# A change to a kernel

A Trainium2 kernel in Tile. Each change is traced through the code before it is run; then its result is given, and at the end why.

## The inputs

From the reference program:

~~~python
kernel_name = 'mk_macaron_d1_jaxref_r8_0da64a'
_drawn_inputs = setup_inputs
def setup_inputs(seed: int=0):
    np.random.seed(seed)
    _w = jnp.asarray
    def _L0_attn_setup():
        import jax, jax.numpy as jnp
        import numpy as np
        BATCH, SEQ, D_EMBED, N_HEADS, D_HEAD = (1, 256, 128, 16, 64)
        MASK_VAL = 10000000000.0
        key = jax.random.key(seed)
        ks = jax.random.split(key, 5)
        s = 1.0 / np.sqrt(D_EMBED).astype(np.float32)
        return {'x': jax.random.normal(ks[0], (BATCH, SEQ, D_EMBED), jnp.float32), 'W_Q': jax.random.normal(ks[1], (N_HEADS, D_HEAD, D_EMBED), jnp.float32) * s, 'W_K': jax.random.normal(ks[2], (N_HEADS, D_HEAD, D_EMBED), jnp.float32) * s, 'W_V': jax.random.normal(ks[3], (N_HEADS, D_HEAD, D_EMBED), jnp.float32) * s, 'W_O': jax.random.normal(ks[4], (N_HEADS, D_EMBED, D_HEAD), jnp.float32) * s}
    _L0_attn_in = _L0_attn_setup()
    def _L0_ffn_setup():
        import jax, jax.numpy as jnp
        import numpy as np
        NEG_INF = jnp.float32(-1000000000.0)
        def _router(x, Wr, br, top_k=2):
            logits = jnp.einsum('bsd,de->bse', x, Wr) + br
            _, top_idx = jax.lax.top_k(logits, top_k)
            num_experts = logits.shape[-1]
            mask = jnp.any(top_idx[..., None] == jnp.arange(num_experts), axis=-2)
            sparse_logits = jnp.where(mask, logits, NEG_INF)
            weights = jax.nn.softmax(sparse_logits, axis=-1)
            return (weights, top_idx, mask)
        key = jax.random.key(seed)
        ks = jax.random.split(key, 8)
        B, S, D, E, H = (4, 256, 128, 8, 512)
        sd = 1.0 / np.sqrt(D)
        sh = 1.0 / np.sqrt(H)
        x = jax.random.normal(ks[0], (B, S, D), dtype=jnp.float32)
        Wr = jax.random.normal(ks[1], (D, E), dtype=jnp.float32) * sd
        br = jnp.zeros((E,), dtype=jnp.float32)
        W1 = jax.random.normal(ks[2], (E, D, H), dtype=jnp.float32) * sd
        b1 = jnp.zeros((E, H), dtype=jnp.float32)
        W2 = jax.random.normal(ks[3], (E, H, D), dtype=jnp.float32) * sh
        b2 = jnp.zeros((E, D), dtype=jnp.float32)
        return {'x': x, 'Wr': Wr, 'br': br, 'W1': W1, 'b1': b1, 'W2': W2, 'b2': b2}
    _L0_ffn_in = _L0_ffn_setup()
    _d = {'L0_attn_x': _L0_attn_in['x'], 'L0_attn_W_Q': _L0_attn_in['W_Q'], 'L0_attn_W_K': _L0_attn_in['W_K'], 'L0_attn_W_V': _L0_attn_in['W_V'], 'L0_attn_W_O': _L0_attn_in['W_O'], 'L0_ffn_Wr': _L0_ffn_in['Wr'], 'L0_ffn_br': _L0_ffn_in['br'], 'L0_ffn_W1': _L0_ffn_in['W1'], 'L0_ffn_b1': _L0_ffn_in['b1'], 'L0_ffn_W2': _L0_ffn_in['W2'], 'L0_ffn_b2': _L0_ffn_in['b2']}
    _x0 = _d['L0_attn_x']
    _d['L0_attn_x'] = jax.random.normal(jax.random.fold_in(jax.random.key(seed), 1), (8, 512, 128), dtype=_x0.dtype)
    del _x0
    return _d
def setup_inputs(seed=0):
    import zlib
    import numpy as np
    out = dict(_drawn_inputs(seed))
    spreads = {'L0_ffn_br': (0.0, 0.1), 'L0_ffn_b1': (0.0, 0.1), 'L0_ffn_b2': (0.0, 0.1)}
    factors = {}
    for name, (base, spread) in spreads.items():
        noise = np.random.default_rng([zlib.crc32(name.encode()), seed]).standard_normal(out[name].shape)
        drawn = base * np.exp(spread * noise) if base else spread * noise
        out[name] = jnp.asarray(drawn.astype(out[name].dtype))
    for name, factor in factors.items():
        out[name] = (out[name] * factor).astype(out[name].dtype)
    return out
~~~

## The kernel

This version passes the check below. Parts that the changes do not touch are left out, as marked.

~~~python
from contextlib import ExitStack, contextmanager, nullcontext
import concourse.bass as bass
import concourse.tile as tile
from concourse import bass_isa, mybir
from concourse._compat import with_exitstack
F32 = mybir.dt.float32
F16 = mybir.dt.float16
BF = mybir.dt.bfloat16
I32 = mybir.dt.int32
AF = mybir.ActivationFunctionType
ALU = mybir.AluOpType
AX = mybir.AxisListType
PSUM = bass.MemoryType.PSUM
DRAM = bass.MemoryType.DRAM
NB, SEQ, D = 8, 512, 128
NH, DH = 16, 64
NE, HID = 8, 512
TS = SEQ // 128
WCOLS = 4 * HID
# ... lines 20 to 23 left out
FIRST, LAST = 0, NB - 1
# ... lines 25 to 28 left out
def drain(steps):
    for _ in steps:
        pass
class Kernel:
    def __init__(self, ctx, tc, a):
        self.ctx, self.tc, self.nc, self.a = ctx, tc, tc.nc, a
        self.groups = 0
        self.wdma = []
        self.pool_gate = None
        self.queued = {}
    def pool(self, name, bufs, **kw):
        return self.ctx.enter_context(self.tc.tile_pool(name=name, bufs=bufs, **kw))
    def constants(self):
# ... lines 42 to 47 stand in the diff
        nc.gpsimd.memset(maskf, 0.0)
        nc.gpsimd.affine_select(
            out=maskf, in_=maskf, pattern=[[-1, 128]], compare_op=ALU.is_ge,
            fill=-(2.0 ** 100), base=0, channel_multiplier=1,
        )
        self.mask = c.tile([128, 512], BF, name="mask")
# ... lines 54 to 61 left out
        self.lowb = c.tile([128, 128], BF, name="lowb")
        nc.vector.tensor_copy(self.lowb, low)
        self.onesb = c.tile([128, 128], BF, name="onesb")
        nc.vector.memset(self.onesb, 1.0)
        self.center = c.tile([128, 128], F32, name="center")
# ... lines 67 to 71 left out
        self.onesp = c.tile([1, 128], F32, name="onesp")
# ... lines 73 to 86 left out
        self.jf = c.tile([24, 64], F32, name="jf")
        nc.vector.tensor_copy(self.jf, ji)
        pi = c.tile([24, 1], I32, name="pi")
        nc.gpsimd.iota(pi, pattern=[[0, 1]], base=0, channel_multiplier=1)
        self.later = c.tile([24, 2], F32, name="later")
        for k in range(2):
            nc.vector.tensor_scalar(
                self.later[:, k : k + 1], pi, float(NE * (k + 1)), -1.0, ALU.is_ge, ALU.mult
            )
# ... lines 96 to 101 stand in the diff
        nc.vector.tensor_scalar(
            self.pick, self.jf[:, 0:NE], self.pf, 1.0 / D, ALU.is_equal, ALU.mult
        )
    def warm_up(self):
        ps = self.mtile([128, 2 * D], "ps_0")
        for _ in range(20):
            self.nc.tensor.matmul(ps, lhsT=self.zero[:, 0:D], rhs=self.zero, start=True, stop=True)
    def pools(self):
        self.small = self.pool("small", 4)
        self.mid = self.pool("mid", 2)
        self.xp = self.pool("x", 5)
        self.rowp = self.pool("rows", 7)
        self.pm = self.pool("pm", 2, space=PSUM)
        self.psS = self.pool("psS", 2, space=PSUM)
        self.psH = self.pool("psH", 1, space=PSUM)
        self.psZ = self.pool("psZ", 2, space=PSUM)
        self.pyf = self.pool("pyf", 1, space=PSUM)
        self.routep = self.pool("routep", 1)
        self.top = self.pool("top", 1)
        self.bx = self.pool("bx", 2)
# ... lines 122 to 128 stand in the diff
        self.A = self.c.tile([128, 2, NH, D], F16, name="A")
        self.wv = self.c.tile([128, 2, NH * DH], F16, name="wvs")
        self.wo = self.c.tile([128, 2, 8, D], F16, name="wos")
        self.room = {
            k: self.dram.tile([max(8 * len(p) + NE - 1 for p in v) * 128, 2 * D], F16, name="xs" + k)
            for k, v in ROOM.items()
        }
    def mtile(self, shape, name):
        return self.pm.tile(shape, F32, name=name, tag="m")
    def rtile(self, shape, name):
        if self.wide:
            return self.mtile(shape, name)
        return self.psH.tile(shape, F32, name=name, tag="h")
    def all_max(self, cols, name):
        ar = self.c.tile([128, cols.shape[1]], F32, name=name + "ar")
        self.nc.gpsimd.partition_all_reduce(ar, cols, 128, bass_isa.ReduceOp.max)
        return ar
    def powers(self, m, p, r):
        nc = self.nc
        nc.vector.tensor_scalar(m, m, 2.0 ** -100, None, ALU.max)
        nc.vector.tensor_scalar(
            p.bitcast(I32), m.bitcast(I32), 0x7F800000, None, ALU.bitwise_and
        )
        nc.vector.reciprocal(r, p)
    def split(self, hi, lo, w, scale):
        nc = self.nc
        nc.scalar.activation(hi, w, AF.Copy, scale=scale)
        nc.vector.scalar_tensor_tensor(lo, w, scale, hi, ALU.mult, ALU.subtract)
    def load_x(self, b, again=False):
        t = self.xp.tile([128, TS, D], F32, name="x")
        src = self.x2d[b] if again else self.a["x"][b].rearrange("(t p) d -> p t d", p=128)
        self.nc.sync.dma_start(out=t, in_=src)
        self.x[b] = t
    def load_weights(self, st):
        nc, a = self.nc, self.a
        w = {}
        w["wr"] = st.tile([128, NE], F32, name="wr")
        w["br"] = st.tile([1, NE], F32, name="br")
        w["b1"] = st.tile([3 * NE, HID], F32, name="b1")
        w["b2"] = st.tile([3 * NE, D], F32, name="b2")
        nc.sync.dma_start(out=w["wr"], in_=a["Wr"])
        nc.sync.dma_start(out=w["br"], in_=a["br"])
        nc.sync.dma_start(out=w["b1"], in_=a["b1"].unsqueeze(0).to_broadcast([3, NE, HID]))
# ... lines 172 to 186 stand in the diff
        w["wq"] = st.tile([DH, NH, D], F32, name="wq")
        w["wk"] = st.tile([DH, NH, D], F32, name="wk")
        nc.sync.dma_start(out=w["wq"], in_=a["WQ"].rearrange("a h e -> h a e"))
        nc.sync.dma_start(out=w["wk"], in_=a["WK"].rearrange("a h e -> h a e"))
    def load_last_weights(self, st, w):
        nc, a = self.nc, self.a
        w["wv"] = st.tile([128, NH * DH], F32, name="wv", tag="w10")
        w["wo"] = st.tile([128, 8, D], F32, name="wo", tag="w11")
        nc.sync.dma_start(out=w["wv"], in_=a["WV"])
        nc.sync.dma_start(out=w["wo"], in_=a["WO"].rearrange("(g p) e -> p g e", p=128))
    def maximum(self, out, src):
        self.nc.vector.tensor_reduce(out, src, AX.X, ALU.max, apply_absolute_value=True)
    def third(self, k, parts, w):
        nc = self.nc
        nc.scalar.copy(parts, w)
        if k < 2:
            nc.vector.scalar_tensor_tensor(
                w, parts, self.later[:, k : k + 1], w, ALU.mult, ALU.add
# ... lines 205 to 314 stand in the diff
                h = 4 * g + j
                nc.tensor.matmul(
# ... lines 317 to 327 stand in the diff
        r = c.tile([128, 3], F32, name="r_a")
        self.powers(ar[:, 0:3], p, r)
        self.rho = c.tile([128, 1], F32, name="rho")
# ... lines 331 to 338 left out
        nc.vector.tensor_scalar(self.u_a, p[:, 2:3], 2.0 ** -8, rr, ALU.mult, ALU.mult)
        nc.vector.tensor_scalar(self.u_a, self.u_a, rr, None, ALU.mult)
        self.u_o = c.tile([128, 1], F32, name="u_o")
# ... lines 342 to 352 stand in the diff
        with self.tc.high_priority(offset=1500) if self.urgent else nullcontext():
            st = self.small.tile([128, n, 6], F32, name=f"bst{n}", bufs=3 if n == TS else 1)
            mv = self.small.tile([128, n, 2], F32, name=f"bmv{n}", bufs=3 if n == TS else 1)
            for i, b in enumerate(seqs):
                for t in range(TS):
                    nc.vector.bn_stats(st[:, TS * i + t, :], self.x[b][:, t, :])
            for t in range(n):
                nc.vector.bn_aggr(mv[:, t, :], st[:, t, :])
            v, r, t2 = (
                self.small.tile([128, n], F32, name=f"{k}{n}", bufs=3 if n == TS else 1)
                for k in ("lnv", "lnr", "lnt")
            )
            g = nc.vector if self.early else g
            g.tensor_scalar(v, mv[:, :, 1], EPS, None, ALU.add)
            g.tensor_scalar(
                r.bitcast(I32), v.bitcast(I32), -0.5, float(0x5F3759DF), ALU.mult, ALU.add
            )
            for _ in range(3):
                g.tensor_tensor(t2, r, r, ALU.mult)
                g.tensor_tensor(t2, t2, v, ALU.mult)
                g.tensor_scalar(t2, t2, -0.5, 1.5, ALU.mult, ALU.add)
                g.tensor_tensor(r, r, t2, ALU.mult)
            if shift:
                g.tensor_tensor(t2, v, r, ALU.mult)
                g.tensor_tensor(mv[:, :, 0], mv[:, :, 0], t2, ALU.subtract)
                g.tensor_scalar(r, r, 4.0, None, ALU.mult)
            else:
                g.tensor_tensor(r, r, self.rho.to_broadcast([128, n]), ALU.mult)
        return {
            b: (mv[:, TS * i : TS * i + TS, 0:1], r[:, TS * i : TS * i + TS])
            for i, b in enumerate(seqs)
        }
    def norm(self, b, st):
        nc, x, g = self.nc, self.x[b], self.nc.gpsimd
        mean, r = st[b]
        with self.tc.high_priority(offset=1500) if self.urgent else nullcontext():
            xn = self.mid.tile([128, TS, D], F32, name="xn")
# ... lines 390 to 400 left out
    def enter(self, piece, i, b, st=None):
        nc = self.nc
        xn = self.norm(b, st or self.stats([b], shift=True))
        rows = self.rowp.tile([128, TS, 2, D], F16, name="rows")
        piece["rows"].append(rows)
        nc.scalar.copy(rows[:, :, 0, :], xn)
        e = nc.vector if self.early else nc.gpsimd
        e.tensor_tensor(rows[:, :, 1, :], xn, rows[:, :, 0, :], ALU.subtract)
        xt = self.mid.tile([128, TS, 2, D], F16, name="xrt", bufs=3)
        self.last_enter = nc.sync.dma_start_transpose(
            xt.rearrange("p t l d -> p (t l) d"), rows.rearrange("p t l d -> p (t l d)")
        ).ins
        piece["xrt", i] = xt
    def logits(self, piece, i, b):
        nc, xt = self.nc, piece["xrt", i]
        ps = self.rtile([128, TS, NE], "ps_r")
        for t in range(TS):
            for k, (wl, xl) in enumerate(((0, 0), (1, 0), (0, 1))):
                nc.tensor.matmul(
                    ps[:, t, :], lhsT=xt[:, t, xl, :], rhs=self.wr[:, wl, :],
                    start=(k == 0), stop=(k == 2),
                )
        nc.vector.tensor_scalar(
            piece["logits"][:, TS * i : TS * i + TS, :], ps, self.u_r, None, ALU.mult
        )
    def open_piece(self, seqs, name):
        T = TS * len(seqs)
        nblk = 2 * T + NE - 1
        lp = self.routep
        piece = {
            "seqs": seqs, "T": T, "nblk": nblk, "rows": [], "name": name,
            "logits": lp.tile([128, T, NE], F32, name="lg" + name),
# ... lines 433 to 435 left out
            "sel": lp.tile([3 * NE, nblk], BF, name="sel" + name),
# ... lines 437 to 441 left out
    def clear(self, k, first, last):
        r = self.room[k][first * 128 : last * 128, :].rearrange("(p r) c -> p r c", p=128)
        self.nc.sync.dma_start(
            out=r, in_=self.zero.unsqueeze(1).to_broadcast([128, last - first, 2 * D])
        )
    def behind(self, ins):
        return nullcontext() if ins is None else self.tc.issue_after(ins)
    def top_two(self, L, T):
        nc, tp = self.nc, self.top
        shape = [128, T, NE]
        r8 = self.r8.unsqueeze(1).to_broadcast(shape)
        m = [tp.tile([128, T], F32, name=f"tm{k}") for k in range(2)]
        oh = [tp.tile(shape, F32, name=f"oh{k}") for k in range(2)]
        v = tp.tile(shape, F32, name="tv")
        iv = tp.tile([128, T], F32, name="ti")
        src = L
        for k in range(2):
            nc.vector.tensor_reduce(m[k], src, AX.X, ALU.max)
            nc.vector.tensor_tensor(v, src, m[k].unsqueeze(2).to_broadcast(shape), ALU.is_equal)
            nc.vector.tensor_tensor(v, v, r8, ALU.mult)
            nc.vector.tensor_reduce(iv, v, AX.X, ALU.max)
            nc.vector.tensor_tensor(oh[k], r8, iv.unsqueeze(2).to_broadcast(shape), ALU.is_equal)
            if k == 0:
# ... lines 465 to 471 stand in the diff
        ex = tp.tile([128, 3, T], F32, name="ex")
        nc.vector.tensor_tensor(ex[:, 0, :], m[0], mm, ALU.subtract)
        nc.vector.tensor_tensor(ex[:, 1, :], m[1], mm, ALU.subtract)
        nc.vector.tensor_scalar(ex[:, 2, :], mm, -1.0, NEG, ALU.mult, ALU.add)
        nc.scalar.activation(ex, ex, AF.Exp)
        den = tp.tile([128, T], F32, name="tden")
# ... lines 478 to 498 stand in the diff
            pool, tag = ((self.psS, "s"), (self.psZ, "z"))[n // 2 % 2]
            hps = pool.tile([128, 512], F32, name="hps", tag=tag)
            for k, (wl, xl) in enumerate(PAIRS):
                nc.tensor.matmul(
                    hps, lhsT=w[:, wl * 512 + q * 128 : wl * 512 + q * 128 + 128],
                    rhs=xt[:, :, xl, :], start=(k == 0), stop=(k == 2),
                )
            h = self.bh.tile([128, 2, 512], F16, name="h")
            nc.scalar.activation(h[:, 0, :], hps, AF.Relu)
            nc.vector.scalar_tensor_tensor(
                h[:, 1, :], hps, 0.0, h[:, 0, :], ALU.max, ALU.subtract
            )
            return h
        count = 4 * NE
        h = {n: first(n) for n in range(2)}
        for n in range(count):
            if n + 2 < count:
                h[n + 2] = first(n + 2)
            e, q = divmod(n, 4)
            w = weights(e)
            if q == 0:
# ... lines 520 to 526 stand in the diff
            for t in range(TS):
                for k, (wl, hl) in enumerate(PAIRS):
                    c = 1024 + wl * 512 + q * 128
                    nc.tensor.matmul(
                        y[:, t, :], lhsT=h[n][:, hl, t * 128 : t * 128 + 128],
                        rhs=w[:, c : c + 128], start=False, stop=(q == 3 and k == 2 and t == TS - 1),
# ... lines 533 to 552 stand in the diff
                    i, before.name,
                    mybir.DependencyInfo(
                        mybir.DependencyClass.NoSync, mybir.DependencyReason.DATA
                    ),
                    reason="in_order",
                )
            self.queued[i.engine] = i
    def dispatch(self, piece):
        nc, tc = self.nc, self.tc
        T, nblk, L = piece["T"], piece["nblk"], piece["logits"]
        tp = self.top
        shape = [128, T, NE]
        m, oh, r8 = self.top_two(L, T)
        M = tp.tile([128, T + 1, NE], BF, name="tM")
        nc.vector.tensor_tensor(M[:, 0:T, :], oh[0], oh[1], ALU.add)
        nc.vector.memset(M[:, T, :], 0.0)
        yield
        ps = self.rtile([128, T + 1, NE], "ps_k")
        nc.tensor.matmul(ps, lhsT=self.lowb, rhs=M, start=True, stop=False)
# ... lines 572 to 581 left out
        wide = nb.unsqueeze(1).to_broadcast([128, NE, NE])
# ... lines 583 to 585 left out
        v = tp.tile(shape, F32, name="tv")
        R = tp.tile(shape, F32, name="tl2")
        nc.vector.tensor_tensor(R, ps[:, 0:T, :], base.unsqueeze(1).to_broadcast(shape), ALU.add)
        pf = tp.tile([128, T, 2], F32, name="pf")
        for k in range(2):
            nc.vector.tensor_tensor(v, oh[k], R, ALU.mult)
            nc.vector.tensor_reduce(pf[:, :, k], v, AX.X, ALU.add)
        nc.vector.tensor_copy(piece["pos"], pf)
        ti = tp.tile([128, NE, NE], F32, name="ttri2")
        nc.vector.tensor_tensor(ti, self.tri, wide, ALU.mult)
        incl = tp.tile([128, NE], F32, name="incl")
        nc.vector.tensor_reduce(incl, ti, AX.X, ALU.add)
        K = 3 * NE
        ge = tp.tile([K, nblk, NE], BF, name="ge")
        nc.vector.tensor_tensor(
            ge, self.jf[:, 0:nblk].unsqueeze(2).to_broadcast([K, nblk, NE]),
            incl[0:K, :].unsqueeze(1).to_broadcast([K, nblk, NE]), ALU.is_ge,
        )
        ef = tp.tile([K, nblk], F32, name="ef")
# ... lines 605 to 612 stand in the diff
        yield from self.dispatch(piece)
        yield
        group = f"scatter{self.groups}"
        self.groups += 1
        for t in range(T):
            for k in range(2):
                ins = nc.gpsimd.indirect_dma_start(
# ... lines 620 to 624 left out
                ins = ins.ins
                tc.declare_no_dep(ins, group=group, reason="the rows written are distinct")
                tc.add_to_no_dep_group(group, ins)
            yield
    def fetch(self, piece, j):
# ... lines 630 to 646 left out
        wt = self.bw.tile([128, WCOLS], F16, name="wt")
        ins = nc.sync.dma_start(
# ... lines 649 to 656 left out
        wt, xt, c = piece["wt", j], piece["xt", j // 4], j % 4 * 128
        hps = (self.psS if self.wide else self.psH).tile(
            [128, 4, 128], F32, name="hps", tag="s" if self.wide else "h"
        )
# ... lines 661 to 674 left out
    def blocks(self, piece):
        nc = self.nc
        nblk = piece["nblk"]
        drain(piece["send"])
# ... lines 679 to 711 left out
    def combine(self, piece, i, b, t):
        nc, x = self.nc, self.x[b]
        drain(piece["work"])
# ... lines 715 to 749 left out
        self.tp = self.pool("tp", 3)
    def attn_in(self, b):
        nc = self.nc
        xn = self.norm(b, self.stats([b], shift=False))
        rows = self.mid.tile([128, 2, TS, D], F16, name="arow")
        nc.scalar.copy(rows[:, 0], xn)
        e = nc.vector if self.early else nc.gpsimd
        last = e.tensor_tensor(rows[:, 1], xn, rows[:, 0], ALU.subtract)
        xt = self.ap.tile([128, 2, SEQ], F16, name="axt")
        nc.sync.dma_start_transpose(
            xt.rearrange("p l (t d) -> p (l t) d", d=128), rows.rearrange("p l t d -> p (l t d)")
        )
        return {"b": b, "xt": xt, "last": last.ins}
# ... lines 763 to 770 left out
        ps = self.mtile([128, 512], "ps_v")
# ... lines 772 to 777 left out
        ps = ps.rearrange("p (h d) -> p h d", d=DH)
# ... lines 779 to 782 left out
        ps = self.mtile([128, 512], "ps_y")
# ... lines 784 to 799 left out
        ps = self.psS.tile([128, 512], F32, name="ps_s", tag="s")
# ... lines 801 to 870 left out
    def attn_out(self, s, i):
        nc, b = self.nc, s["b"]
        ps = self.mtile([128, D], "ps_o")
        n = 0
        for half in range(2):
            for c in range(4):
                for wl, zl in PAIRS:
                    nc.tensor.matmul(
                        ps, lhsT=s["zT", half][:, i, zl * 4 + c, :],
# ... lines 880 to 884 left out
        nc.vector.scalar_tensor_tensor(
            x[:, i, :], ps, self.u_o, x[:, i, :], ALU.mult, ALU.add
# ... lines 887 to 889 left out
    def run(self):
        nc = self.nc
        self.early = True
        self.wide = True
# ... lines 894 to 896 left out
        p1 = [self.open_piece(s, f"a{i}") for i, s in enumerate(FFN1)]
        p2 = [self.open_piece(s, f"b{i}") for i, s in enumerate(FFN2)]
        where1 = {b: (p, i) for p in p1 for i, b in enumerate(p["seqs"])}
        where2 = {b: (p, i) for p in p2 for i, b in enumerate(p["seqs"])}
        where2[LAST] = None
# ... lines 902 to 942 stand in the diff
        for h in range(2):
            self.project(seqs[0], h)
        self.early = False
        self.wide = False
        N = NB * 8
        events, paced = [], []
        def at(t, f, *args):
            events.append((t, f, args))
        def pace(gen, units, t0, t1):
            paced.append([gen, units, t0, t1, 0])
        def tick(t):
            events.sort(key=lambda e: e[0])
            while events and events[0][0] <= t:
                _, f, args = events.pop(0)
# ... lines 957 to 971 left out
        def enter(p, i, b):
            with self.behind(self.pool_gate):
                self.enter(p, i, b)
# ... lines 975 to 1037 left out
        for i, b in enumerate(p2[2]["seqs"]):
            drain(self.finish(p2[2], i, b))
        for t in range(TS):
            self.attn_out(seqs[LAST], t)
        self.early = True
        ends["rows"].clear()
        self.enter(ends, 0, LAST)
        self.logits(ends, 0, LAST)
        wts = {}
        def fetched(e):
            if e not in wts:
                wts[e] = self.bw.tile([128, WCOLS], F16, name="wt")
                with self.behind(self.wdma[-1]):
                    nc.sync.dma_start(out=wts[e], in_=self.wd[e])
            return wts[e]
# ... lines 1053 to 1059 stand in the diff
        nc.sync.dma_start(
            out=self.a["out"][LAST].rearrange("(t p) d -> p t d", p=128), in_=self.x[LAST]
        )
@with_exitstack
def macaron(ctx: ExitStack, tc: tile.TileContext, a):
    Kernel(ctx, tc, a).run()
def kernel(**inputs):
    import numpy as np
    import concourse.bacc as bacc
    from concourse.bass_utils import run_bass_kernel_spmd
    i = {k: np.asarray(v) for k, v in inputs.items()}
    host = {
# ... lines 1072 to 1074 left out
        "WV": i["L0_attn_W_V"].reshape(NH * DH, D).T,
# ... lines 1076 to 1095 left out
~~~

## The check

Each version is built for the chip and then run in the instruction-level simulator with its race detector on. The run must end, and the outputs must be finite and agree with the reference within bounds. A version can fail by a data race, a semaphore race, a deadlock, NaN or inf, wrong values, a read of memory that it has not written, or a refusal by the build. The simulator fills memory that was never written with NaN and refuses most reads of bytes that still belong to an earlier tile. Tile gives a tile its slot at its first write; tiles of one tag take their slots in the order in which the code first writes them, while other ready work may be reordered; a deadlock over slots is found when the kernel is built.

## Change 1, to the kernel above

~~~diff
--- before.py
+++ after.py
@@ -42,6 +42,9 @@
         nc = self.nc
         c = self.pool("const", 1)
         self.c = c
+        self.lift = c.tile([128, 2], F32, name="lift")
+        nc.vector.memset(self.lift[:, 0:1], 2.0 ** 3)
+        nc.vector.memset(self.lift[:, 1:2], 2.0 ** 12)
         self.zero = c.tile([128, 2 * D], F16, name="zero")
         nc.vector.memset(self.zero, 0.0)
         maskf = c.tile([128, 128], F32, name="maskf")
@@ -96,6 +99,14 @@
         nc.vector.tensor_scalar(pi, pi, NE - 1, None, ALU.bitwise_and)
         self.pf = c.tile([24, 1], F32, name="pf")
         nc.vector.tensor_copy(self.pf, pi)
+        nc.vector.tensor_scalar(pi, pi, NE - 2, None, ALU.bitwise_and)
+        pe = c.tile([24, 1], F32, name="pe")
+        nc.vector.tensor_copy(pe, pi)
+        self.pair = c.tile([24, NE // 2], F32, name="pair")
+        nc.vector.tensor_scalar(
+            self.pair, self.jf[:, 0:NE].rearrange("p (g k) -> p g k", k=2)[:, :, 0], pe, None,
+            ALU.is_equal,
+        )
         self.one_hot = c.tile([3 * NE, NE], BF, name="one_hot")
         nc.vector.tensor_scalar(self.one_hot, self.jf[:, 0:NE], self.pf, None, ALU.is_equal)
         self.pick = c.tile([3 * NE, NE], BF, name="pick")
@@ -122,7 +133,7 @@
         self.bw = self.pool("bw", 5)
         self.bh = self.pool("bh", 4)
         self.by = self.pool("by", 2)
-        self.gp = self.pool("gp", 4)
+        self.gp = self.pool("gp", 3)
         self.dram = self.pool("dram", 1, space=DRAM)
         self.x = {}
         self.x2d = self.dram.tile([NB, 128, TS, D], F32, name="x2d")
@@ -172,15 +183,13 @@
         nc.sync.dma_start(out=w["b2"], in_=a["b2"].unsqueeze(0).to_broadcast([3, NE, D]))
         w["w1"] = [st.tile([128, 2, HID], F32, name=f"w1{g}", tag=f"w1{g}") for g in range(4)]
         w["w2"] = [st.tile([128, 2, 4, D], F32, name=f"w2{g}") for g in range(4)]
-        for g in range(4):
-            e = slice(2 * g, 2 * g + 2)
-            nc.sync.dma_start(out=w["w1"][g], in_=a["W1"][e].rearrange("e d h -> d e h"))
-        self.load_w2(w, 0)
+        self.load_pair(w, 0)
         return w
-    def load_w2(self, w, g):
-        self.nc.sync.dma_start(
-            out=w["w2"][g],
-            in_=self.a["W2"][2 * g : 2 * g + 2].rearrange("e (q p) d -> p e q d", p=128),
+    def load_pair(self, w, g):
+        nc, a, e = self.nc, self.a, slice(2 * g, 2 * g + 2)
+        nc.sync.dma_start(out=w["w1"][g], in_=a["W1"][e].rearrange("e d h -> d e h"))
+        nc.sync.dma_start(
+            out=w["w2"][g], in_=a["W2"][e].rearrange("e (q p) d -> p e q d", p=128)
         )
     def load_more_weights(self, st, w):
         nc, a = self.nc, self.a
@@ -205,110 +214,101 @@
             )
     def bound(self, out, junk, w):
         return self.nc.scalar.activation(junk, w, AF.Abs, accum_out=out).ins
-    def scale(self, cols, name, lift, p, s):
-        nc = self.nc
-        ar = self.all_max(cols, name)
-        m = self.c.tile([128, 1], F32, name=name + "m")
-        nc.vector.tensor_reduce(m, ar, AX.X, ALU.max)
-        self.powers(m, p, s)
-        nc.vector.tensor_scalar(s, s, lift, None, ALU.mult)
-    def weights(self, st, w, ends):
+    def first_steps(self, st, w, ends):
         nc, c = self.nc, self.c
         self.wd = self.dram.tile([NE, 128, WCOLS], F16, name="wd")
-        wst = [st.tile([128, 2, WCOLS], F16, name=f"wst{g}") for g in range(4)]
-        mx = st.tile([128, 9], F32, name="mx")
-        mxr = st.tile([128, 1], F32, name="mxr")
-        s = c.tile([128, 3], F32, name="s_f")
-        p = c.tile([128, 3], F32, name="p_f")
-        b1 = st.tile([3 * NE, HID], BF, name="b1s")
+        w["st"] = [st.tile([128, 2, WCOLS], F16, name=f"wst{g}") for g in range(4)]
+        w["b1s"] = st.tile([3 * NE, HID], BF, name="b1s")
+        w["b1m"] = st.tile([128, 1], F32, name="b1m")
+        w["hot"] = [c.tile([3 * NE, 2], BF, name=f"hot{g}") for g in range(4)]
         self.b2 = c.tile([3 * NE, D], BF, name="b2s")
-        b2 = st.tile([3 * NE, D], BF, name="b2p")
-        self.wr = c.tile([128, 2, NE], F16, name="wrs")
-        self.u_r = c.tile([128, 1], F32, name="u_r")
-        nc.vector.memset(mx[:, 4:5], 0.0)
-        self.maximum(mx[0:NE, 4:5], w["b1"][0:NE])
-        self.third(0, b1, w["b1"])
+        self.u_y = c.tile([128, 4], F32, name="u_y")
+        s_y = c.tile([128, 4], F32, name="s_y")
+        w["sy"] = s_y
+        nc.vector.memset(w["b1m"], 0.0)
+        self.maximum(w["b1m"][0:NE, :], w["b1"][0:NE])
+        self.third(0, w["b1s"], w["b1"])
         self.enter(ends, 0, FIRST)
         for g in range(1, 4):
-            self.load_w2(w, g)
-        nc.vector.tensor_scalar(mx[0:NE, 4:5], mx[0:NE, 4:5], 1.0 / D, None, ALU.mult)
-        ps_r = self.mtile([128, NE], "ps_wr")
-        nc.tensor.matmul(ps_r, lhsT=self.center, rhs=w["wr"], start=True, stop=False)
-        nc.tensor.matmul(ps_r, lhsT=self.onesp, rhs=w["br"], start=False, stop=True)
-        self.third(1, b1, w["b1"])
-        self.third(2, b1, w["b1"])
-        def w1_bound(g):
-            self.maximum(mx[:, g : g + 1], w["w1"][g].rearrange("p e h -> p (e h)"))
-        def w2_bound(g):
-            self.bound(
-                mx[:, 5 + g : 6 + g], wst[g][:, 0, 1024:2048],
-                w["w2"][g].rearrange("p e q d -> p (e q d)"),
-            )
-        where = [(self.psS, "s"), (self.psS, "s"), (self.psZ, "z"), (self.psZ, "z"),
-                 (self.psH, "h"), (self.pyf, "y"), (self.pm, "m"), (self.psZ, "z")]
+            self.load_pair(w, g)
+        self.third(1, w["b1s"], w["b1"])
+        ps = self.mtile([128, NE], "ps_wr")
+        nc.tensor.matmul(ps, lhsT=self.center, rhs=w["wr"], start=True, stop=False)
+        nc.tensor.matmul(ps, lhsT=self.onesp, rhs=w["br"], start=False, stop=True)
+        mx = st.tile([128, 2], F32, name="mxr")
+        self.maximum(mx[:, 0:1], ps)
+        nc.vector.tensor_scalar(mx[:, 1:2], w["b1m"], 1.0 / D, None, ALU.mult)
+        self.third(2, w["b1s"], w["b1"])
+        m = self.all_max(mx, "r")
+        w["b1m"] = m[:, 1:2]
+        p = c.tile([128, 1], F32, name="p_r")
+        s = c.tile([128, 1], F32, name="s_r")
+        self.powers(m[:, 0:1], p, s)
+        nc.vector.tensor_scalar(s, s, 2.0 ** 5, None, ALU.mult)
+        self.u_r = c.tile([128, 1], F32, name="u_r")
+        nc.vector.tensor_scalar(self.u_r, p, 2.0 ** -7, None, ALU.mult)
+        self.wr = c.tile([128, 2, NE], F16, name="wrs")
+        self.split(self.wr[:, 0, :], self.wr[:, 1, :], ps, s)
+    def pair_weights(self, st, w, g):
+        nc, c, wst = self.nc, self.c, w["st"][g]
+        mx = st.tile([128, 2], F32, name="mx", bufs=2)
+        self.maximum(mx[:, 0:1], w["w1"][g].rearrange("p e h -> p (e h)"))
+        self.bound(mx[:, 1:2], wst[:, 0, 1024:2048], w["w2"][g].rearrange("p e q d -> p (e q d)"))
+        yield
         w1c = []
-        def center(e):
-            pool, tag = where[e]
-            ps = pool.tile([128, HID], F32, name="ps_w1", tag=tag)
+        for k in range(2):
+            ps = self.mtile([128, HID], "ps_w1")
             nc.tensor.matmul(
-                ps, lhsT=self.center, rhs=w["w1"][e // 2][:, e % 2, :], start=True, stop=False
+                ps, lhsT=self.center, rhs=w["w1"][g][:, k, :], start=True, stop=False
             )
             nc.tensor.matmul(
-                ps, lhsT=self.pick[:, e : e + 1].to_broadcast([3 * NE, 128]), rhs=b1,
-                start=False, stop=True,
+                ps, lhsT=self.pick[:, 2 * g + k : 2 * g + k + 1].to_broadcast([3 * NE, 128]),
+                rhs=w["b1s"], start=False, stop=True,
             )
             w1c.append(ps)
-        def w1_split(e):
-            we = wst[e // 2][:, e % 2]
-            self.split(we[:, 0:512], we[:, 512:1024], w1c[e], s[:, 0:1])
-        def w2_split(e):
-            we = wst[e // 2][:, e % 2]
+        m = self.all_max(mx, f"f{g}")
+        nc.vector.tensor_tensor(m[:, 0:1], m[:, 0:1], w["b1m"], ALU.max)
+        p = c.tile([128, 2], F32, name=f"p_f{g}")
+        s = c.tile([128, 2], F32, name=f"s_f{g}")
+        self.powers(m, p, s)
+        nc.vector.tensor_tensor(s, s, self.lift, ALU.mult)
+        yield
+        for k in range(2):
+            self.split(wst[:, k, 0:512], wst[:, k, 512:1024], w1c[k], s[:, 0:1])
+            if k == 0:
+                s_y = w["sy"][:, g : g + 1]
+                nc.vector.tensor_scalar(s_y, s[:, 0:1], 4.0, s[:, 1:2], ALU.mult, ALU.mult)
+                nc.vector.tensor_scalar(
+                    w["hot"][g], self.one_hot[:, 2 * g : 2 * g + 2], s_y[0 : 3 * NE, :], None,
+                    ALU.mult,
+                )
+                nc.vector.tensor_scalar(
+                    self.u_y[:, g : g + 1], p[:, 0:1], 2.0 ** -18, p[:, 1:2], ALU.mult, ALU.mult
+                )
+            yield
+        for k in range(2):
             self.split(
-                we[:, 1024:1536], we[:, 1536:2048],
-                w["w2"][e // 2][:, e % 2].rearrange("p q d -> p (q d)"), s[:, 1:2],
-            )
-            if e % 2 == 1:
-                g = e // 2
+                wst[:, k, 1024:1536], wst[:, k, 1536:2048],
+                w["w2"][g][:, k].rearrange("p q d -> p (q d)"), s[:, 1:2],
+            )
+            if k == 1:
                 self.last_wd = nc.sync.dma_start(
-                    out=self.wd[2 * g : 2 * g + 2].rearrange("e p c -> p e c"), in_=wst[g]
+                    out=self.wd[2 * g : 2 * g + 2].rearrange("e p c -> p e c"), in_=wst
                 ).ins
-        w1_bound(0)
-        self.maximum(mxr, ps_r)
-        self.scale(mxr, "r", 2.0 ** 5, p[:, 2:3], s[:, 2:3])
-        self.split(self.wr[:, 0, :], self.wr[:, 1, :], ps_r, s[:, 2:3])
-        nc.vector.tensor_scalar(self.u_r, p[:, 2:3], 2.0 ** -7, None, ALU.mult)
-        for e in range(7):
-            center(e)
-            if e % 2 == 1:
-                w1_bound(e // 2 + 1)
-        for k in range(3):
-            self.third(k, b2, w["b2"])
-        self.scale(mx[:, 0:5], "f0", 2.0 ** 3, p[:, 0:1], s[:, 0:1])
-        w2_bound(0)
-        w2_bound(1)
-        self.logits(ends, 0, FIRST)
-        for e in range(3):
-            w1_split(e)
-        center(7)
-        w2_bound(2)
-        w1_split(3)
-        w2_bound(3)
-        self.scale(mx[:, 5:9], "f1", 2.0 ** 12, p[:, 1:2], s[:, 1:2])
-        for e in range(4, 8):
-            w1_split(e)
-        self.u_y = c.tile([128, 1], F32, name="u_y")
-        nc.vector.tensor_scalar(
-            self.u_y, p[:, 0:1], 2.0 ** -18, p[:, 1:2], ALU.mult, ALU.mult
-        )
-        s_y = c.tile([128, 1], F32, name="s_y")
-        nc.vector.tensor_scalar(s_y, s[:, 0:1], 4.0, s[:, 1:2], ALU.mult, ALU.mult)
-        nc.vector.tensor_scalar(self.b2, b2, s_y[0 : 3 * NE, :], None, ALU.mult)
-        w2_split(0)
-        return [wst[e // 2][:, e % 2] for e in range(NE)], w2_split
+            yield
+    def pairs_done(self, w):
+        nc, K = self.nc, 3 * NE
+        v = self.c.tile([K, 4], F32, name="syv")
+        nc.vector.tensor_tensor(v, self.pair, w["sy"][0:K, :], ALU.mult)
+        self.s_y = self.c.tile([K, 1], F32, name="sye")
+        nc.vector.tensor_reduce(self.s_y, v, AX.X, ALU.add)
+        self.hot = self.c.tile([K, NE], BF, name="hot")
+        nc.vector.tensor_scalar(self.hot, self.one_hot, self.s_y, None, ALU.mult)
     def attn_weights(self, st, w):
         nc, c = self.nc, self.c
         A = [st.tile([128, 8, D], F32, name="A32", tag=f"w1{2 + g}") for g in range(2)]
         mx = st.tile([128, 6], F32, name="mx2")
+        self.load_last_weights(st, w)
         for g in range(4):
             ps = self.mtile([128, 4, D], "ps_a")
             for j in range(4):
@@ -317,11 +317,15 @@
                     ps[:, j, :], lhsT=w["wk"][:, h, :], rhs=w["wq"][:, h, :], start=True, stop=True
                 )
             nc.scalar.copy(A[g // 2][:, g % 2 * 4 : g % 2 * 4 + 4, :], ps)
+            yield
         for g in range(4):
             Ag = A[g // 2][:, g % 2 * 4 : g % 2 * 4 + 4]
             self.maximum(mx[:, 2 + g : 3 + g], Ag.rearrange("p h d -> p (h d)"))
+            if g % 2 == 1:
+                yield
         self.maximum(mx[:, 0:1], w["wv"])
-        self.maximum(mx[:, 1:2], w["wo"].rearrange("p g e -> p (g e)"))
+        self.bound(mx[:, 1:2], self.wo[:, 0], w["wo"].rearrange("p g e -> p (g e)"))
+        yield
         ar = self.all_max(mx, "a")
         nc.vector.tensor_reduce(ar[:, 2:3], ar[:, 2:6], AX.X, ALU.max)
         p = c.tile([128, 3], F32, name="p_a")
@@ -342,11 +346,17 @@
         nc.vector.tensor_scalar(
             self.u_o, p[:, 0:1], 2.0 ** -19, p[:, 1:2], ALU.mult, ALU.mult
         )
-        self.split(self.wv[:, 0], self.wv[:, 1], w["wv"], s[:, 0:1])
+        yield
         for g in range(2):
             h = slice(8 * g, 8 * g + 8)
             self.split(self.A[:, 0, h], self.A[:, 1, h], A[g], s[:, 2:3])
-        self.split(self.wo[:, 0], self.wo[:, 1], w["wo"], s[:, 1:2])
+            yield
+        self.split(self.wv[:, 0], self.wv[:, 1], w["wv"], s[:, 0:1])
+        yield
+        nc.scalar.activation(self.wo[:, 0], w["wo"], AF.Copy, scale=s[:, 1:2])
+        nc.gpsimd.tensor_scalar(w["wo"], w["wo"], s[:, 1:2], None, ALU.mult)
+        nc.gpsimd.tensor_tensor(self.wo[:, 1], w["wo"], self.wo[:, 0], ALU.subtract)
+        yield
     def stats(self, seqs, shift):
         nc, g = self.nc, self.nc.gpsimd
         n = TS * len(seqs)
@@ -465,7 +475,7 @@
                 src = tp.tile(shape, F32, name="tl2")
                 nc.vector.scalar_tensor_tensor(src, oh[0], -3e38, L, ALU.mult, ALU.add)
         return m, oh, r8
-    def shares(self, m, T, out):
+    def shares(self, m, oh, T, out):
         nc, tp = self.nc, self.top
         mm = tp.tile([128, T], F32, name="mm")
         nc.vector.tensor_scalar(mm, m[0], NEG, None, ALU.max)
@@ -478,21 +488,31 @@
         nc.vector.tensor_tensor(den, ex[:, 0, :], ex[:, 1, :], ALU.add)
         nc.vector.scalar_tensor_tensor(den, ex[:, 2, :], NE - 2.0, den, ALU.mult, ALU.add)
         nc.vector.reciprocal(den, den)
-        nc.vector.tensor_scalar(den, den, self.u_y, None, ALU.mult)
         for k in range(2):
-            nc.vector.tensor_tensor(out[:, :, k], ex[:, k, :], den, ALU.mult)
-    def dense(self, b, piece, weights):
+            nc.vector.tensor_tensor(ex[:, k, :], ex[:, k, :], den, ALU.mult)
+        if out is None:
+            return ex
+        v = tp.tile([128, T, NE], F32, name="tv")
+        u = tp.tile([128, T], F32, name="ti")
+        for k in range(2):
+            nc.vector.tensor_tensor(
+                v.rearrange("p t (g k) -> p t g k", k=2),
+                oh[k].rearrange("p t (g k) -> p t g k", k=2),
+                self.u_y.unsqueeze(1).unsqueeze(3).to_broadcast([128, T, 4, 2]), ALU.mult,
+            )
+            nc.vector.tensor_reduce(u, v, AX.X, ALU.add)
+            nc.vector.tensor_tensor(out[:, :, k], ex[:, k, :], u, ALU.mult)
+    def dense(self, b, piece, weights, hot):
         nc, x = self.nc, self.x[b]
         xt = piece["xrt", 0]
         m, oh, _ = self.top_two(piece["logits"], TS)
-        w2 = self.top.tile([128, TS, 2], F32, name="w2")
-        self.shares(m, TS, w2)
+        ex = self.shares(m, oh, TS, None)
         shape = [128, TS, NE]
-        wt = self.top.tile(shape, F32, name="wts")
+        share = self.top.tile(shape, F32, name="share")
         for k in range(2):
-            wide = w2[:, :, k : k + 1].to_broadcast(shape)
+            wide = ex[:, k, :].unsqueeze(2).to_broadcast(shape)
             nc.vector.tensor_tensor(oh[k], oh[k], wide, ALU.mult)
-        nc.vector.tensor_tensor(wt, oh[0], oh[1], ALU.add)
+        nc.vector.tensor_tensor(share, oh[0], oh[1], ALU.add)
         def first(n):
             e, q = divmod(n, 4)
             w = weights(e)
@@ -520,7 +540,7 @@
                 pool, tag = ((self.pyf, "y"), (self.psH, "h"))[e % 2]
                 y = pool.tile([128, TS, D], F32, name="yps", tag=tag)
                 nc.tensor.matmul(
-                    y, lhsT=self.one_hot[:, e : e + 1].to_broadcast([3 * NE, 128]),
+                    y, lhsT=hot(e).to_broadcast([3 * NE, 128]),
                     rhs=self.b2.unsqueeze(1).to_broadcast([3 * NE, TS, D]),
                     start=True, stop=False,
                 )
@@ -533,20 +553,35 @@
                     )
             del h[n]
             if q == 3:
-                for t in range(TS):
-                    nc.vector.scalar_tensor_tensor(
-                        x[:, t, :], y[:, t, :], wt[:, t, e : e + 1], x[:, t, :],
-                        ALU.mult, ALU.add,
+                if e % 2 == 0:
+                    wt = self.top.tile([128, TS, 2], F32, name="wt", bufs=2)
+                    nc.vector.tensor_scalar(
+                        wt, share[:, :, e : e + 2], self.u_y[:, e // 2 : e // 2 + 1], None, ALU.mult
                     )
+                if e == NE - 1 or self.early:
+                    for t in range(TS):
+                        nc.vector.scalar_tensor_tensor(
+                            x[:, t, :], y[:, t, :], wt[:, t, e % 2 : e % 2 + 1], x[:, t, :],
+                            ALU.mult, ALU.add,
+                        )
+                else:
+                    yw = self.mid.tile([128, TS, D], F32, name="xn")
+                    for t in range(TS):
+                        nc.scalar.activation(
+                            yw[:, t, :], y[:, t, :], AF.Copy, scale=wt[:, t, e % 2 : e % 2 + 1]
+                        )
+                    nc.gpsimd.tensor_tensor(x, x, yw, ALU.add)
             yield
     @contextmanager
-    def in_order(self):
+    def in_order(self, *engines):
         traced = self.nc.cur_bb.bb.instructions
         last = traced[-1]
         yield
         assert traced is self.nc.cur_bb.bb.instructions
         start = next(k for k in reversed(range(len(traced))) if traced[k] is last) + 1
         for i in traced[start:]:
+            if i.engine not in engines:
+                continue
             before = self.queued.get(i.engine)
             if before is not None:
                 self.tc.add_manual_dep(
@@ -605,8 +640,10 @@
         nc.vector.tensor_reduce(ef, ge, AX.X, ALU.add)
         nc.vector.tensor_scalar(ef, ef, NE - 1.0, None, ALU.min)
         nc.vector.tensor_copy(piece["eid"], ef[0:1, :])
-        nc.vector.tensor_scalar(piece["sel"], ef, self.pf, None, ALU.is_equal)
-        self.shares(m, T, piece["w"])
+        nc.vector.tensor_scalar(
+            piece["sel"], ef, self.pf, self.s_y, ALU.is_equal, ALU.mult
+        )
+        self.shares(m, oh, T, piece["w"])
     def scatter(self, piece):
         nc, tc, T = self.nc, self.tc, piece["T"]
         assert len(piece["rows"]) == len(piece["seqs"])
@@ -902,41 +939,85 @@
         logits = self.routep.tile([128, TS, NE], F32, name="lg")
         ends = {"rows": [], "logits": logits}
         with self.tc.tile_pool(name="stage", bufs=1) as st:
-            with self.in_order():
+            PE, ACT, DVE, POOL, SP = (
+                e.engine for e in (nc.tensor, nc.scalar, nc.vector, nc.gpsimd, nc.sync)
+            )
+            with self.in_order(PE, ACT, DVE, SP):
                 self.warm_up()
                 self.load_x(FIRST)
                 w = self.load_weights(st)
-                first, w2_split = self.weights(st, w, ends)
+                self.first_steps(st, w, ends)
                 self.load_more_weights(st, w)
                 for b in (1, 2, 3, 4):
                     self.load_x(b)
-                e = 1
-                for n, _ in enumerate(self.dense(FIRST, ends, lambda e: first[e])):
-                    if n % 2 == 0 and e < NE:
-                        w2_split(e)
-                        e += 1
-            with self.behind(self.last_wd):
-                self.load_last_weights(st, w)
-            self.attn_weights(st, w)
+                pairs = [self.pair_weights(st, w, g) for g in range(4)]
+                next(pairs[0])
+                next(pairs[0])
+                for k in range(3):
+                    self.third(k, self.b2, w["b2"])
+                next(pairs[0])
+                self.logits(ends, 0, FIRST)
+                for _ in range(2):
+                    next(pairs[0])
+                next(pairs[1])
+                next(pairs[1])
+            self.early = False
+            with self.in_order(PE, ACT, DVE):
+                attn = self.attn_weights(st, w)
+                def route():
+                    p = p1[0]
+                    m = self.stats(p["seqs"], shift=True)
+                    yield
+                    yield
+                    yield
+                    for i, b in enumerate(p["seqs"]):
+                        self.enter(p, i, b, m)
+                        yield
+                    yield
+                    yield
+                    for i, b in enumerate(p["seqs"]):
+                        self.logits(p, i, b)
+                    yield
+                    yield from p["send"]
+                routing = route()
+                plan = {}
+                def at(step, *when):
+                    for n in when:
+                        plan.setdefault(n, []).append(step)
+                at(pairs[1], 0, 1, 2, 3)
+                at(pairs[2], 3, 5, 8, 9, 10, 11)
+                at(pairs[3], 12, 14, 17, 18, 19, 20)
+                at(routing, 2, 3, 4, 6, 8, 12, 13, 16, 24, 26, *range(27, 32))
+                at(attn, 14, 15, 16, 17, 21, 22, 23, 25, 28, 29, 30)
+                def weights(e):
+                    return w["st"][e // 2][:, e % 2]
+                def hot(e):
+                    return w["hot"][e // 2][:, e % 2 : e % 2 + 1]
+                for n, _ in enumerate(self.dense(FIRST, ends, weights, hot)):
+                    for g in plan.get(n, []):
+                        next(g, None)
+                    if n == 23:
+                        self.pairs_done(w)
+                        self.clear("a", 0, 31)
+                drain(attn)
+                drain(routing)
+            self.clear("b", 0, 47)
+            p = p1[1]
             self.urgent = False
-            self.early = False
-            for p, k in ((p1[0], "a"), (p1[1], "b")):
-                m = self.stats(p["seqs"][0:2], shift=True)
-                for i, b in enumerate(p["seqs"]):
-                    if i == 2:
-                        for later in p["seqs"][2:]:
-                            self.load_x(later)
-                        m.update(self.stats(p["seqs"][2:], shift=True))
-                    self.enter(p, i, b, m)
-                    self.logits(p, i, b)
-                with self.behind(self.last_enter):
-                    self.clear(k, 0, {"a": 31, "b": 47}[k])
-                drain(p["send"])
+            m = self.stats(p["seqs"][0:2], shift=True)
+            for i, b in enumerate(p["seqs"]):
+                if i == 2:
+                    for later in p["seqs"][2:]:
+                        self.load_x(later)
+                    m.update(self.stats(p["seqs"][2:], shift=True))
+                self.enter(p, i, b, m)
+                self.logits(p, i, b)
+            drain(p["send"])
             self.urgent = True
         self.attn_pools()
-        seqs = {}
         self.early = True
-        seqs[0] = self.attn_in(0)
+        with self.in_order(PE, ACT, DVE):
+            seqs = {0: self.attn_in(0)}
         self.pool_gate = None
         for t in range(TS):
             self.values(seqs[0], 0, t)
@@ -1053,7 +1134,7 @@
         for e in range(4):
             fetched(e)
         n = 0
-        for _ in self.dense(LAST, ends, fetched):
+        for _ in self.dense(LAST, ends, fetched, lambda e: self.hot[:, e : e + 1]):
             n += 1
             if n % 4 == 0:
                 fetched(min(n // 4 + 3, NE - 1))
~~~

### Trace

1. Hunks in the diff's order.
   - `constants`: adds `lift` [128,2] and `pair` [24,4], plus `pe`. Pool `gp` goes from 4 to 3 buffers.
   - Loading: `load_pair` replaces `load_w2`.
   - `weights` becomes `first_steps`, the generator `pair_weights` and `pairs_done`. There is now a scale per pair, and `u_y` and `sy` are [128,4]. The centred W1 goes to `mtile` (pool `pm`, tag `m`, 2 banks) instead of eight banks in four pools.
   - `attn_weights` becomes a generator; `ps_a` still uses tag `m`, and half of the `wo` split moves to gpsimd.
   - `shares` and `dense` take per-pair scales, a `hot` callback and `yw` (tag `xn`).
   - `in_order` takes an engine filter. `dispatch` scales `sel` by `s_y`.
   - `run` gets a step plan that interleaves the pairs, the routing and the attention weights with `dense`.

2. Constants. `jf[:, 0:NE]` viewed as (g k) at k=0 gives 0,2,4,6. `pi` was masked with 7 and is now masked with 6 after `pf` copied it, so `pe` is the even expert of the row's pair. `pair` is therefore a [24,4] one-hot, and multiplied by `sy[0:24]` and summed it picks the row's pair scale. Shapes agree.

3. Steps of `pair_weights`. Call 1 does the bounds. Call 2 allocates two `ps_w1`, centres both and computes the scale. Calls 3 and 4 split W1 for k=0 and k=1. Calls 5 and 6 split W2 for k=0 and k=1, and call 6 also writes `wd`. A pair needs six calls.

4. Does every pair get six? `pairs[1]` gets two `next` calls plus `at(pairs[1], 0, 1, 2, 3)`: six. `pairs[2]` gets 3,5,8,9,10,11: six. `pairs[3]` gets 12,14,17,18,19,20: six. `pairs[0]` gets `next`, `next`, then one after the thirds, then `for _ in range(2)`: five. No `at(pairs[0], ...)` exists. So `wst[:, 1, 1024:2048]` of pair 0 is never written, because `bound` writes its junk only to `wst[:, 0, 1024:2048]`. `wd[0:2]` is never stored either. `dense` reads `w[:, c : c + 128]` with c≥1024 for e=1 at n=4, which is memory never written. That is a real fault once the kernel runs.

5. Tag `m` in the ordered preamble. `ps_0` is released after its matmuls and `ps_wr` after its split. Pair 0 then holds both banks. `next` number 3 splits k=0 and frees one, and `logits(ends, 0, FIRST)` takes `ps_r` there, since `wide` is True. Call 4 frees the other. Pair 1 takes both at its call 2 and frees them at n=0 and n=1. Nothing in between asks for tag `m`.

6. Pair 2 holds both banks from n=5 to n=8 and 9. What else runs then? Routing at n=6 and n=8 runs `enter` for sequences, which uses a DMA transpose and no PSUM in its printed lines. In `dense`, `hps` uses tags `s` and `z`, and `y` uses `y` and `h`. No request for `m` appears there.

7. Pair 3 makes call 1 at n=12 and call 2 at n=14, then splits at n=17 and n=18. So two `ps_w1` tiles hold both slots of `self.pm = self.pool("pm", 2, space=PSUM)` from n=14. `at(pairs[3], ...)` is registered before `at(attn, 14, 15, 16, 17, ...)`, so at n=14 the centring comes first and then `attn_weights` starts. Its first step does `ps = self.mtile([128, 4, D], "ps_a")`, four matmuls, and `nc.scalar.copy(A[g // 2]..., ps)`. This is the third live tile of tag `m`.

8. Can `ps_a` get a slot? A slot frees only after the last reader of a `ps_w1`. Those readers are the `activation` (ACT) and the `scalar_tensor_tensor` (DVE) of `split(..., w1c[k], ...)` at n=17 and 18. Could that split be scheduled ahead of the copy? The whole region is under `with self.in_order(PE, ACT, DVE)`, which adds an edge from each ACT instruction to the next in code order. The ACT copy of `ps_a` was traced at n=14, and the split's activation at n=17. So split waits for copy, copy waits for the `ps_a` matmuls, those wait for a bank, and the bank waits for the split. The cycle is closed by printed lines on every schedule.

9. Might the engine filter drop that edge? ACT is `nc.scalar.engine`, and `in_order` skips only engines that were not passed, so ACT is kept. The n=15 and n=16 `ps_a` tiles and the routing's logits at n=16 (its eighth call if the piece has two sequences) would queue up behind the same banks.

10. Stage tags. `A32` with tag `w12` is first written at n=14, after pair 2's last read of `w1[2]` at n=5. `A32` with tag `w13` is written at n=16, after pair 3's centring at n=14. `wv` and `wo` reuse `w10` and `w11`, whose readers are earlier in code. These do not add a cycle.

11. `s_y` is set by `pairs_done` at n=23. Routing enters `dispatch` at n=24 and reads `self.s_y` at its end, so the name exists in time. `sel` in BF holds 0 or a power of two, which is exact.

12. Operands. The gpsimd `wo` operations read and write SBUF only, and `yw` is evacuated from PSUM by ACT before gpsimd adds it. The two pointer scalars `self.pf, self.s_y` are both F32. No illegal operand is visible. The SBUF total cannot be formed from the printed parts.

13. Weighing. There are two faults: pair 0's missing sixth call, which would give an unwritten read in the simulator, and the tag `m` cycle at n=14 to 17. The cycle concerns slots and holds on every schedule, so the build should meet it before anything is simulated. The forecast is a deadlock, with the unwritten `wst` half as the fault behind it.

Verdict before the run: it deadlocks (chance of passing: 2 in 100).

### Result

The version deadlocked.

~~~text
DeadlockException: Deadlock detected!
Tile x_1582 (needed by I-1583, InstDMACopy from kernel.py::171) is waiting for a slot of tag 'x' (without tag= or offset=, a tile's tag is its name) of pool 'x' (bufs=5); all of that tag's slots are held by x_1578, x_1580, x_245, x_359, x_361.
Tile ps_a_912 (needed by I-913, InstMatmult from kernel.py::316) is waiting for a slot of tag 'm' of pool 'pm' (bufs=2); all of that tag's slots are held by ps_w1_890, ps_w1_893.
If the tiles on a line above must be live at the same time, raise bufs= for their tag or give some of them another tag.
  line 1172, in kernel: with tile.TileContext(nc, schedule_with_timeline_sim=True) as tc:
~~~

## Why change 1 failed

Another version passed the same check. Against the failing version:

~~~diff
--- before.py
+++ after.py
@@ -36,6 +36,7 @@
         self.wdma = []
         self.pool_gate = None
         self.queued = {}
+        self.pulse = []
     def pool(self, name, bufs, **kw):
         return self.ctx.enter_context(self.tc.tile_pool(name=name, bufs=bufs, **kw))
     def constants(self):
@@ -524,10 +525,11 @@
                     rhs=xt[:, :, xl, :], start=(k == 0), stop=(k == 2),
                 )
             h = self.bh.tile([128, 2, 512], F16, name="h")
-            nc.scalar.activation(h[:, 0, :], hps, AF.Relu)
-            nc.vector.scalar_tensor_tensor(
+            a = nc.scalar.activation(h[:, 0, :], hps, AF.Relu)
+            d = nc.vector.scalar_tensor_tensor(
                 h[:, 1, :], hps, 0.0, h[:, 0, :], ALU.max, ALU.subtract
             )
+            self.pulse.append((a.ins, d.ins))
             return h
         count = 4 * NE
         h = {n: first(n) for n in range(2)}
@@ -962,7 +964,7 @@
                 next(pairs[1])
                 next(pairs[1])
             self.early = False
-            with self.in_order(PE, ACT, DVE):
+            with self.tc.high_priority(offset=3000):
                 attn = self.attn_weights(st, w)
                 def route():
                     p = p1[0]
@@ -984,7 +986,8 @@
                 def at(step, *when):
                     for n in when:
                         plan.setdefault(n, []).append(step)
-                at(pairs[1], 0, 1, 2, 3)
+                at(pairs[0], 0)
+                at(pairs[1], 1, 2, 3, 4)
                 at(pairs[2], 3, 5, 8, 9, 10, 11)
                 at(pairs[3], 12, 14, 17, 18, 19, 20)
                 at(routing, 2, 3, 4, 6, 8, 12, 13, 16, 24, 26, *range(27, 32))
@@ -994,8 +997,10 @@
                 def hot(e):
                     return w["hot"][e // 2][:, e % 2 : e % 2 + 1]
                 for n, _ in enumerate(self.dense(FIRST, ends, weights, hot)):
-                    for g in plan.get(n, []):
-                        next(g, None)
+                    a, d = self.pulse[max(0, n - 1)]
+                    with self.behind(a), self.behind(d):
+                        for g in plan.get(n, []):
+                            next(g, None)
                     if n == 23:
                         self.pairs_done(w)
                         self.clear("a", 0, 31)
~~~

At `n` = 14 the plan first resumes `pairs[3]`, whose centring takes two `ps_w1` tiles, then starts `attn_weights`, which asks for `ps_a`. All three use tag `m`, and `self.pool("pm", 2, space=PSUM)` gives two slots. The message shows `ps_a_912` waiting on `ps_w1_890` and `ps_w1_893`.

Those slots are released after the `split` calls traced at `n` = 17 and 18. `in_order(PE, ACT, DVE)` chains every ACT instruction to the previous one. So the split's `nc.scalar.activation` stands behind `nc.scalar.copy(A[g // 2]...)` of `n` = 14, which needs `ps_a`, which needs a slot. The loop has no exit under any ordering. The rule comes from the code (`in_order`'s `add_manual_dep`) and the message.

The `x_1582` line is likely a consequence of the halted `dense`.

The repair keeps both tiles at `n` = 14 but replaces `in_order` with `high_priority(offset=3000)`. Pacing now comes from `self.behind(a), self.behind(d)` on the `pulse` pair, an older `dense` activation and its vector op, neither needing `ps_a`. No edge joins the split to the copy, so the split can go first and free a slot. That is a cure. Earlier, `weights(...)` finished all the centring and the W1 splits, the last readers of the centred tiles, and `attn_weights` ran after that, outside `in_order`; only W2 splits, which hold no PSUM tile, were left for the `dense` loop.

On a chip. The build stops while the instructions are being ordered, so no program exists and nothing reaches a chip.

The trace in hindsight. Steps 7 and 8 decided it: two `ps_w1` live from `n` = 14, and an ACT chain placing the split behind the copy of `ps_a`. Counting tiles and instructions from `ps_w1_890` through that code reaches `ps_a_912`, so the holders are pair 3's.

Step 1 is false in "eight banks in four pools": the removed `where` names five pools (`psS`, `psZ`, `psH`, `pyf`, `pm`) and seven distinct slots, since `psZ` stands three times with two buffers. Nothing rested on it.

Step 4's second fault, five calls for `pairs[0]` against six needed, is real by the code though not run. The passing version lacks it: `at(pairs[0], 0)` supplies the sixth. The three `x` tiles 1578, 1580 and 1582 fit five sequences in the second piece and two in the first, likely confirming step 9's condition.

To carry over. When generator steps are interleaved inside a region that chains each engine in code order, list the live tiles of each shared tag at every step, and check that the last reader of each holder is traced before the next request that would exceed `bufs`. Also count each generator's resumptions against its yields.
